# A change to a kernel

A Trainium2 kernel in raw Bass. Each change is traced through the code before it is run; then its result is given, and at the end why.

## The inputs

From the reference program:

~~~python
kernel_name = 'mk_xattn_ffn_d1_seqx_r8_5beb38'
~~~

The reference program's inputs, by name, type and shape:

~~~text
x: float32 [4, 256, 512]
ctx_1024: float32 [4, 64, 128]
mask_SxS2_ff0: float32 [256, 64]
L0_ffn_w1: float32 [1792, 512]
L0_ffn_w1_scale: float32 [14, 4]
L0_ffn_w3: float32 [1792, 512]
L0_ffn_w3_scale: float32 [14, 4]
L0_ffn_w2: float32 [512, 1792]
L0_ffn_w2_scale: float32 [4, 14]
~~~

## The kernel

This version passes the check below. Parts that the changes do not touch are left out, as marked.

~~~python
from contextlib import ExitStack
import numpy as np
import concourse.bass as bass
from concourse import mybir
F32 = mybir.dt.float32
F32R = mybir.dt.float32r
ALU = mybir.AluOpType
ACT = mybir.ActivationFunctionType
AX = mybir.AxisListType
P = 128
B, S, T, D, INTER = 4, 256, 64, 512, 1792
OCTS = D // P
GROUPS = 8
HALVES = T // 32
TB = S // 32
BLOCK = 2 * S
TILE = 128
CHUNKS = INTER // P
STEPS = B * CHUNKS
SLOTS = 3 * CHUNKS
EPS = 1e-5
SCALE = 0.25
RING = 9
H_BUFS = 3
LAG = 2
RAW = 2
ATTS = 4
EXPS = 4
def chunk_of(n):
    return n % CHUNKS if n // CHUNKS % 2 == 0 else CHUNKS - 1 - n % CHUNKS
# ... lines 31 to 46 left out
LOADS, LOAD_OF = plan_loads()
EARLY = 9
AHEAD = EARLY // 3
SCALED_BY_POOL = (1, 1)
ROUNDED_EARLY = (2, 3)
LATER = CHUNKS - RING
def piece_slots():
    at = {}
    for m in range(EARLY, 3 * CHUNKS):
        slot = m - EARLY if m < EARLY + 3 else 4 + (m - EARLY - 3) * (SLOTS - 8) // (3 * CHUNKS - EARLY - 3)
        at.setdefault(slot, []).append(divmod(m, 3))
    for k in range(CHUNKS, len(LOADS)):
        p, j = 1 + (k - CHUNKS) // LATER, (k - CHUNKS) % LATER
        for kind in range(3):
            at.setdefault(SLOTS * p + 3 * (3 + 2 * j) + 2 * kind, []).append((k, kind))
    return at
PIECES = piece_slots()
ROUNDED_BY_ACT = (0,)
def nt(b, which, j):
    return 4 * b + 2 * which + j
OCTET_AT = {OCTS * b + o: [6, SLOTS + 1, 2 * SLOTS + 1][b - 1] + 7 * o for b in range(1, B) for o in range(OCTS)}
MASKED = [q for q in OCTET_AT if q >= 2 * OCTS and q % OCTS]
SCORE = {at: q for q, at in OCTET_AT.items()}
SPREAD = {at + 2: q for q, at in OCTET_AT.items()}
SUBTRACT = {at + 2 + ((at + 2) % 3 == 1): q for q, at in OCTET_AT.items()}
WEIGHT = {at + 4: q for q, at in OCTET_AT.items()}
VALUE = {at + 5: q for q, at in OCTET_AT.items()}
NORM_AT = {(1, 0): (None, 4), (1, 1): (35, 39), (2, 0): (36, 41), (2, 1): (SLOTS + 30, SLOTS + 35),
           (3, 0): (SLOTS + 32, SLOTS + 38), (3, 1): (2 * SLOTS + 30, 2 * SLOTS + 35)}
TURN = {turn: norm for norm, (turn, back) in NORM_AT.items() if turn is not None}
BACK = {back: norm for norm, (turn, back) in NORM_AT.items()}
def masked(q):
    return q in MASKED
def build(nc, xq, xr, kd, vd, mask, sel, scales, w1, w3, w2, out):
    with ExitStack() as ctx:
        def sb(name, shape, dt=F32):
            return ctx.enter_context(nc.sbuf_tensor(name, shape, dt))
        def sem(name):
            return ctx.enter_context(nc.semaphore(name))
        xs = sb("xs", [P, OCTS, B * S])
        kt = sb("kt", [P, B, GROUPS * HALVES, 32])
        vp = sb("vp", [P, B, OCTS, 32])
        mask_split = sb("mask_split", [P, S], F32R)
        sel_p = sb("sel_p", [P, 2, HALVES, 32], F32R)
        ident = sb("ident", [P, P])
        pick_top = sb("pick_top", [P, 8])
        ones_p = sb("ones_p", [P, 2, 16])
        spare = sb("spare", [P, 2])
        nhalf = sb("nhalf", [P, 2])
        norms = 4 * B
        stat6 = sb("stat6", [P, norms, 6])
        mv = sb("mv", [P, norms, 2])
        ve = sb("ve", [P, norms])
        root = sb("root", [P, norms])
        newton = sb("newton", [P, norms, 2])
        rstd = sb("rstd", [P, norms])
        x_tok = sb("x_tok", [P, 2, D])
        xn = sb("xn", [P, OCTS, S])
        xn_hi = sb("xn_hi", [P, 2, OCTS, S], F32R)
        xn_lo = sb("xn_lo", [P, 2, OCTS, S], F32R)
# ... lines 107 to 115 left out
        inv = sb("inv", [P, 2 * TB, 2])
# ... lines 117 to 129 left out
        s_ps = ctx.enter_context(nc.psum_tensor("s_ps", [P, 4, BLOCK], F32))
        f_ps = ctx.enter_context(nc.psum_tensor("f_ps", [P, 4, BLOCK], F32))
# ... lines 132 to 141 left out
        const_pool = sem("const_pool")
# ... lines 143 to 151 left out
        scl_done = sem("scl_done")
        dve_link = sem("dve_link")
        pool_link = sem("pool_link")
        x_turned = sem("x_turned")
        ln_stat = sem("ln_stat")
        ln_root = sem("ln_root")
        ln_rstd = sem("ln_rstd")
        ln_norm = sem("ln_norm")
        x_back = sem("x_back")
        xn_done = sem("xn_done")
        xn_hi_done = sem("xn_hi_done")
        xn_lo_done = sem("xn_lo_done")
        xs_read = sem("xs_read")
        tok_done = sem("tok_done")
        top_max = sem("top_max")
        top_turned = sem("top_turned")
        rows_done = sem("rows_done")
        s_done = sem("s_done")
        masks_in = sem("masks_in")
        m_done = sem("m_done")
        sh_done = sem("sh_done")
        e_done = sem("e_done")
        mask_scaled = sem("mask_scaled")
        v_done = sem("v_done")
        a_done = sem("a_done")
# ... lines 177 to 189 left out
        FOURS = [s_ps, f_ps]
        def half_exp(j, i):
            return FOURS[j][:, :, i * S:(i + 1) * S], e[:, 2 * j + i, :, :]
        def half_out(j):
            return [s_ps[:, 2 - 2 * j + k, :] for k in range(2)]
        def t_bank(b, which, j, turned=False):
            if b == 0:
                return f_ps[:, 2 + j, :] if turned or which == 0 else s_ps[:, 2 + j, :]
            if (b, which) == (1, 0) and turned:
                return f_ps[:, j, :]
            return s_ps[:, 2 + j, :] if which == 0 else s_ps[:, j, :]
        def scaled(k, kind):
            return OCTS * (k + 1 - (kind == SCALED_BY_POOL[1] and k >= SCALED_BY_POOL[0]))
        def y_bank(b, o):
            return s_ps[:, o, 0:S] if b == B - 1 else y_ps[:, o // 2, o % 2 * S:(o % 2 + 1) * S]
        def tokens(b, j):
            return slice(b * S + j * TILE, b * S + (j + 1) * TILE)
        def key_rows(b, r, w):
            row = 32 * r + 16 * w
            return kt[row:row + 16, b, :, :], kd[b].rearrange("(w r d) x (q t) -> w r d x q t", w=2, r=4, q=4)[w, r, :, :, r, :]
        block = ctx.enter_context(nc.Block())
        @block.sync
        def _(sp):
            def load_x(b):
                for j in range(2):
                    sp.dma_start(xs[:, :, tokens(b, j)], xr[b, :, :, j * TILE:(j + 1) * TILE]).then_inc(in_x[2 * b + j], 16)
            def load_keys(b, row_tiles):
                for r in row_tiles:
                    for w in range(2):
                        dst, src = key_rows(b, r, w)
                        sp.dma_start(dst, src).then_inc(in_k[b], 16)
            def load_values(b):
                groups = vd[b].rearrange("p (o w h) c -> p o w h c", w=2, h=2)
                for w in range(2):
                    for half in range(HALVES):
                        row = 64 * w + 32 * half
                        sp.dma_start(vp[row:row + 32, b, :, :], groups[0:32, :, w, half, 0:32]).then_inc(in_v[b], 16)
            def load_weights(k):
                for kind in range(3):
                    if k >= RAW:
                        sp.wait_ge(w_lo_done[kind], k - RAW + 1)
                    sp.dma_start(w_raw[:, kind, k % RAW, :, :], [w1, w3, w2][kind][LOADS[k][0], :, :, :])\
                      .then_inc(in_w[kind][k % RAW], 16)
            def store(b):
                for half in range(2):
                    sp.wait_ge(y_taken, 2 * b + half + 1)
                    sp.dma_start(out[b // 2, :, 2 * half:2 * half + 2, b % 2 * S:b % 2 * S + S],
                                 xs[:, 2 * half:2 * half + 2, b * S:(b + 1) * S]).then_inc(out_done, 16)
            sp.dma_start(sel_raw[:, HALVES, :], sel[:, HALVES, :]).then_inc(in_ident, 16)
            load_x(0)
            sp.dma_start(mask_raw[:, :], mask).then_inc(in_mask, 16)
            sp.dma_start(sel_raw[:, 0:HALVES, 0:2 * 32], sel[:, 0:HALVES, 0:2 * 32]).then_inc(in_sel, 16)
            load_keys(0, range(2))
            sp.dma_start(scl[:, :, :, :], scales).then_inc(in_scl, 16)
            load_weights(0)
            load_weights(1)
            load_values(0)
            load_x(1)
            load_keys(1, range(4))
            load_values(1)
            for k in range(2, len(LOADS)):
                load_weights(k)
                if k in (5, 9):
                    load_x((k + 3) // 4)
                if k in (6, 10):
                    load_keys((k + 2) // 4, range(0, 2))
                if k in (7, 11):
                    load_keys((k + 1) // 4, range(2, 4))
                if k in (8, 12):
                    load_values(k // 4)
                if k >= CHUNKS and (k - CHUNKS) % LATER == RAW - 1:
                    store((k - CHUNKS) // LATER)
            for o in range(OCTS):
                sp.wait_ge(y_taken, 2 * (B - 1) + o + 1)
                sp.dma_start(out[(B - 1) // 2, :, o, (B - 1) % 2 * S:(B - 1) % 2 * S + S], xs[:, o, (B - 1) * S:B * S]).then_inc(out_done, 16)
            sp.wait_ge(out_done, 16 * (2 * (B - 1) + OCTS))
        @block.tensor
        def _(pe):
            def warm(count):
                for _ in range(count):
                    pe.matmul(s_ps[:, 0, :], zeros[:, 0:P], zeros[:, :], start=True, stop=True)
            def turn(b, which, j):
                if which == 0:
                    pe.wait_ge(in_x[2 * b + j], 16)
                    if b >= 2:
                        pe.wait_ge(a_done, OCTS * b)
                else:
                    pe.wait_ge(r_done, OCTS * (b + 1))
                dst = t_bank(b, which, j, True)
                for o in range(OCTS):
                    last = pe.transpose(dst[:, o * P:(o + 1) * P], xs[:, o, tokens(b, j)], ident[:, :])
                last.then_inc(x_turned, 1)
            def back(b, which, j):
                k = nt(b, which, j)
                pe.wait_ge(ln_norm, k + 1)
                dst = t_bank(b, which, j)
                for o in range(OCTS):
                    last = pe.transpose(dst[:, o * P:(o + 1) * P], x_tok[:, k % 2, o * P:(o + 1) * P], ident[:, :])
                last.then_inc(x_back, 1)
            select = sel_p[:, :, :, :].rearrange("p w h t -> p (w h t)")
            def keys(b, o, r):
                return kt[32 * r:32 * r + 32, b, 4 * o:4 * o + 4, :].rearrange("p x t -> p (x t)")
            def token_masks(j, banks):
                for dst in banks:
                    pe.matmul(dst.rearrange("p (o x) -> p o x", o=OCTS), mask_split[:, j * TILE:(j + 1) * TILE],
                              select.unsqueeze(1).broadcast_to([P, OCTS, P]), start=True, stop=False, skip_group_check=True)
            def token_scores(j):
                pe.wait_ge(xn_done, j + 1)
                banks = [s_ps, f_ps][j]
                for o in range(OCTS):
                    for r in range(4):
                        last = pe.matmul(banks[:, r, o * P:(o + 1) * P], xn[32 * r:32 * r + 32, o, j * TILE:(j + 1) * TILE],
                                         keys(0, o, r), start=False, stop=(o == OCTS - 1), skip_group_check=True)
                last.then_inc(tok_done, 1)
            def half_masks(j, r):
                pe.matmul(FOURS[j][:, r, :].rearrange("p (o s) -> p o s", o=OCTS), select,
                          mask_split[:, j * TILE:(j + 1) * TILE].unsqueeze(1).broadcast_to([P, OCTS, TILE]), start=True, stop=False,
                          skip_group_check=True)
            def half_rows(j):
                if j == 0:
                    pe.wait_ge(top_max, 1)
                    half_masks(0, 0)
                    half_masks(0, 1)
                pe.wait_ge(top_max, 2 + j)
                pe.transpose(FOURS[j][:, 3, 0:P], tops[:, j, :, :, :].rearrange("p r k z -> p (r k z)"), ident[:, :]).then_inc(top_turned, 1)
            def half_scores(j):
                banks = FOURS[j]
# ... lines 317 to 322 left out
                for o in range(OCTS):
                    for r in range(4):
                        last = pe.matmul(banks[:, r, o * TILE:(o + 1) * TILE], keys(0, o, r), xn[32 * r:32 * r + 32, o, at],
                                         start=False, stop=False, skip_group_check=True)
                last.then_inc(s_done, 2)
            def half_shift(j):
                if j == 0:
                    pe.wait_ge(sel_done, 1)
                at = slice(j * TILE, (j + 1) * TILE)
                for o in range(OCTS):
                    for r in range(4):
                        row = slice(32 * r, 32 * r + 32)
                        last = pe.matmul(FOURS[j][:, r, o * TILE:(o + 1) * TILE],
                                         top_sel[row, 2 * o:2 * o + 2, :].rearrange("p w t -> p (w t)"), top_rows[row, at],
                                         start=False, stop=True, skip_group_check=True)
                last.then_inc(sh_done, 2)
            def half_sums(j, i):
                pe.wait_ge(e_done, 2 if j == 0 else 3 + i)
                weights = half_exp(j, i)[1]
                sums = half_out(j)[1][:, i * S:(i + 1) * S]
                for r in range(4):
                    last = pe.matmul(sums[32 * r:32 * r + 32, :], ones_p[:, :, :].rearrange("p w d -> p (w d)"), weights[:, r, :],
                                     start=True, stop=True, skip_group_check=True)
                if i == 1:
                    last.then_inc(sums_done, 1)
            def half_values(j, i):
                if (j, i) == (0, 0):
                    pe.wait_ge(in_v[0], 16 * 4)
                weights = half_exp(j, i)[1]
                values = half_out(j)[0][:, i * S:(i + 1) * S]
                for o in range(2):
                    for r in range(4):
                        last = pe.matmul(values[32 * r:32 * r + 32, o * TILE:(o + 1) * TILE], vp[:, 0, 2 * i + o, :],
                                         weights[:, r, o * TILE:(o + 1) * TILE], start=True, stop=True, skip_group_check=True)
                last.then_inc(v_done, 1)
            def sum_turn_input(j):
                for o in range(OCTS):
                    last = pe.matmul(t_bank(0, 1, j, True)[:, o * P:(o + 1) * P], xs[:, o, tokens(0, j)], ident[:, :],
                                     start=(o == 0), stop=False, skip_group_check=True)
                last.then_inc(xs_read, 1)
            def sum_turn_attention(j):
                pe.wait_ge(a_done, 2 * j + 2)
                for o in range(OCTS):
                    last = pe.matmul(t_bank(0, 1, j, True)[:, o * P:(o + 1) * P], att[:, o, j * TILE:(j + 1) * TILE], ident[:, :],
                                     start=False, stop=(o == OCTS - 1), skip_group_check=True)
                last.then_inc(x_turned, 1)
            def scores(q):
                b, o = divmod(q, OCTS)
                if o == 0:
                    pe.wait_ge(xn_done, 2 * (b + 1))
                    pe.wait_ge(in_k[b], 16 * 8)
                if not masked(q):
                    for r in range(4):
                        if r == 3:
                            pe.wait_ge(a_done, q)
                        pe.matmul(s_ps[:, r, 0:S], select, mask_split[:, :], start=True, stop=False, skip_group_check=True)
                for r in range(4):
                    if masked(q) and r in (0, 3):
                        pe.wait_ge(masks_in, 2 * MASKED.index(q) + 1 + (r == 3))
                    last = pe.matmul(s_ps[:, r, 0:S], keys(b, o, r), xn[32 * r:32 * r + 32, o, :], start=False, stop=False,
                                     skip_group_check=True)
                last.then_inc(s_done, 1)
            def values(q):
                b, o = divmod(q, OCTS)
                if o == 0:
                    pe.wait_ge(in_v[b], 16 * 4)
                pe.wait_ge(e_done, q + 1)
                dst = s_ps[:, 3, :]
                for r in range(4):
                    pe.matmul(dst[32 * r:32 * r + 32, S:2 * S], ones_p[:, :, :].rearrange("p w d -> p (w d)"),
                              e[:, q % EXPS, r, :], start=True, stop=True)
                for r in range(4):
                    last = pe.matmul(dst[32 * r:32 * r + 32, 0:S], vp[:, b, o, :], e[:, q % EXPS, r, :], start=True, stop=True)
                last.then_inc(v_done, 1)
            def attention(slot):
                if slot in VALUE:
                    values(VALUE[slot])
                if slot in SCORE:
                    scores(SCORE[slot])
                for j in range(2):
                    if slot in TURN:
                        turn(*TURN[slot], j)
                    if slot in BACK:
                        back(*BACK[slot], j)
            def hidden_half(n, kind):
# ... lines 408 to 425 left out
                if first:
                    pe.wait_ge(xn_lo_done, 2 * (b + 1))
                    for o in range(OCTS):
                        last = pe.matmul(dst, w_hi[:, ring, kind, o, :], xn_lo[:, b % 2, o, :], start=False, stop=(o == OCTS - 1))
                last.then_inc([g_done, u_done][kind], 1)
            def output_weights(n):
                k = LOAD_OF[n]
                if k >= AHEAD:
                    pe.wait_ge(w_hi_done[2], k + 1 - AHEAD)
                pe.wait_ge(w_lo_done[2], k + 1)
                pe.wait_ge(h_hi_done, n + 1)
                pe.wait_ge(h_lo_done, n + 1)
            def output_part(n, o):
                b, ring = n // CHUNKS, LOADS[LOAD_OF[n]][1]
                hi, lo = h_hi[:, n % H_BUFS, :], h_lo[:, n % H_BUFS, :]
                y = y_bank(b, o)
                fresh = n % CHUNKS == 0 and (o % 2 == 0 or b == B - 1)
                pe.matmul(y, w_hi[:, ring, 2, o, :], hi, start=fresh, stop=False, skip_group_check=True)
                pe.matmul(y, w_hi[:, ring, 2, o, :], lo, start=False, stop=False, skip_group_check=True)
                return pe.matmul(y, w_lo[:, ring, 2, o, :], hi, start=False, stop=(n % CHUNKS == CHUNKS - 1), skip_group_check=True)
            def output_step(n):
                b = n // CHUNKS
                if n % CHUNKS == 0 and 0 < b < B - 1:
                    pe.wait_ge(y_taken, 2 * b)
                output_weights(n)
                for o in range(OCTS):
                    last = output_part(n, o)
                    if o % 2 == 1:
                        last.then_inc(y_done, 1)
            def last_outputs():
                output_weights(STEPS - 2)
                for o in range(OCTS):
                    output_part(STEPS - 2, o)
                    if o == 0:
                        output_weights(STEPS - 1)
                    output_part(STEPS - 1, o).then_inc(y_done, 1)
            def step(n):
                hidden_half(n, 0)
                if n < STEPS - CHUNKS:
                    attention(3 * n)
                hidden_half(n, 1)
                if n < STEPS - CHUNKS:
                    attention(3 * n + 1)
                if n >= LAG:
                    output_step(n - LAG)
                if n < STEPS - CHUNKS:
                    attention(3 * n + 2)
            pe.wait_ge(const_pool, 3)
            warm(7)
            pe.wait_ge(ident_done, 1)
# ... lines 476 to 488 left out
            half_rows(0)
            half_scores(0)
            half_rows(1)
            half_shift(0)
            half_scores(1)
            half_shift(1)
            for j in range(2):
                for i in range(2):
                    half_sums(j, i)
                for i in range(2):
                    half_values(j, i)
            for j in range(2):
                sum_turn_input(j)
                sum_turn_attention(j)
            for j in range(2):
                turn(1, 0, j)
            warm(6)
            back(0, 1, 0)
            back(0, 1, 1)
            warm(4)
            for n in range(STEPS):
                step(n)
            last_outputs()
        @block.vector
        def _(dve):
            links = [0]
            def after(ins):
                links[0] += 1
                ins.then_inc(dve_link, 1)
                return links[0]
            def link(ins):
                dve.wait_ge(dve_link, after(ins))
            def statistics(b, which, j):
                k = nt(b, which, j)
                dve.wait_ge(x_turned, k + 1)
                link(dve.bn_stats(stat6[:, k, :], t_bank(b, which, j, True)))
                if b > 0:
                    dve.bn_aggr(mv[:, k, :], stat6[:, k, :]).then_inc(ln_stat, 1)
                else:
                    link(dve.bn_aggr(mv[:, k, :], stat6[:, k, :]))
                    dve.tensor_scalar(ve[:, k:k + 1], mv[:, k, 1:2], EPS, None, ALU.add).then_inc(ln_stat, 1)
            def newton_of(k):
                dve.wait_ge(ln_stat, k + 1)
                dve.wait_ge(ln_root, k // 2 + 1)
                v, y, t, z = ve[:, k:k + 1], root[:, k:k + 1], newton[:, k, 0:1], newton[:, k, 1:2]
                link(dve.tensor_scalar(t, y, y, v, ALU.mult, ALU.mult))
                link(dve.tensor_scalar(z, t, -0.5, 1.5, ALU.mult, ALU.add))
                dve.tensor_scalar(rstd[:, k:k + 1], z, y, None, ALU.mult).then_inc(ln_rstd, 1)
            def normalise(b, which, j):
                k = nt(b, which, j)
                dve.wait_ge(ln_stat, k + 1)
                dve.wait_ge(ln_rstd, k + 1)
                if k >= 2:
                    dve.wait_ge(x_back, k - 1)
                dve.tensor_scalar(x_tok[:, k % 2, :], t_bank(b, which, j, True), mv[:, k, 0:1], rstd[:, k:k + 1],
                                  ALU.subtract, ALU.mult).then_inc(ln_norm, 1)
            def low_half(b, j):
                dve.wait_ge(xn_hi_done, 2 * b + j + 1)
                at = (slice(None), b % 2, slice(None), slice(j * TILE, (j + 1) * TILE))
                dve.tensor_tensor(xn_lo[at], t_bank(b, 1, j).rearrange("p (o t) -> p o t", o=OCTS), xn_hi[at].bitcast(F32),
                                  ALU.subtract).then_inc(xn_lo_done, 1)
            def token_maxima(j):
                dve.wait_ge(tok_done, j + 1)
                for r in ((slice(0, 2), slice(2, 4)) if j == 0 else (slice(0, 4),)):
                    dve.tensor_reduce(tops[:, j, r, 0, :], FOURS[j][:, r, :].rearrange("p r (z t) -> p r z t", t=T), AX.X,
                                      ALU.max).then_inc(top_max, 1)
            def half_weigh(j):
                values, sums = half_out(j)
                blocks = xn[:, 2 * j:2 * j + 2, :].rearrange("p o s -> p (o s)").rearrange("p (a c) -> p a c", c=32)
                inverse = x_tok[:, j, :]
                dve.wait_ge(sums_done, j + 1)
                link(dve.transpose(blocks, sums.rearrange("p (a c) -> p a c", c=32)))
                link(dve.reciprocal(inv[:, :, :], blocks.rearrange("p a (w d) -> p a w d", w=2)[:, :, :, 0]))
                link(dve.transpose(inverse.rearrange("p (a w d) -> p a w d", w=2, d=16),
                                   inv[:, :, :].unsqueeze(3).broadcast_to([P, 2 * TB, 2, 16])))
                dve.wait_ge(v_done, 2 * j + 2)
                dve.tensor_tensor(att[:, :, j * TILE:(j + 1) * TILE], values.rearrange("p (o t) -> p o t", o=OCTS),
                                  inverse.rearrange("p (o t) -> p o t", o=OCTS), ALU.mult).then_inc(a_done, 2)
            def maxima(q):
                dve.wait_ge(s_done, q + 1)
                link(dve.tensor_reduce(max2[:, 0, :].rearrange("p (x a) -> p x a", x=4),
                                       s_ps[:, :, 0:S].rearrange("p x (a c) -> p x a c", c=32), AX.X, ALU.max, apply_transpose=True))
                for block in range(3):
                    after(dve.tensor_reduce(max2[32 * block:32 * block + 32, 1, :],
                                            max2[32 * (block ^ 1):32 * (block ^ 1) + 32, 0, :].unsqueeze(2), AX.X, ALU.max))
                link(dve.tensor_reduce(max2[96:128, 1, :], max2[64:96, 0, :].unsqueeze(2), AX.X, ALU.max))
                link(dve.tensor_reduce(maxs[:, :], max2[:, :, :].rearrange("p k x -> p x k"), AX.X, ALU.max))
            def spread(q):
                shifted = e[:, q % EXPS, :, :]
                dve.wait_ge(v_done, q - EXPS + 1)
                link(dve.transpose(shifted.rearrange("p x (a c) -> p (x a) c", c=32), maxs[:, :].unsqueeze(2).broadcast_to([P, 32, 32])))
            def subtract(q):
                shifted = e[:, q % EXPS, :, :]
                dve.tensor_tensor(shifted, s_ps[:, :, 0:S], shifted, ALU.subtract).then_inc(m_done, 1)
            def weigh(q):
                src = s_ps[:, 3, :]
                dve.wait_ge(v_done, q + 1)
                link(dve.transpose(sums_t[:, :, :, :].rearrange("p a w d -> p a (w d)"),
                                   src[:, S:2 * S].rearrange("p (a c) -> p a c", c=32)))
                link(dve.reciprocal(inv[:, 0:TB, :], sums_t[:, :, :, 0]))
                dve.wait_ge(a_done, q)
                link(dve.transpose(rows[:, :].rearrange("p (a w d) -> p a w d", w=2, d=16),
                                   inv[:, 0:TB, :].unsqueeze(3).broadcast_to([P, TB, 2, 16])))
                dve.wait_ge(r_done, max(q - ATTS + 1, OCTS))
                dve.tensor_tensor(att[:, q % ATTS, :], src[:, 0:S], rows[:, :], ALU.mult).then_inc(a_done, 1)
            def gate(n):
                dve.wait_ge(th_done, n + 1)
                dve.scalar_tensor_tensor(out=tg[:, :], in0=th[:, :], scalar=1.0, in1=g_ps[:, 0:S], op0=ALU.add,
                                         op1=ALU.mult).then_inc(tg_done, 1)
            def hidden(n):
                dve.wait_ge(u_done, n + 1)
                dve.wait_ge(tg_done, n + 1)
                if n >= 2:
                    dve.wait_ge(h_lo_done, n - 1)
                dve.tensor_tensor(h[:, n % 2, :], tg[:, :], u_ps[:, 0:S], ALU.mult).then_inc(h_done, 1)
            def output(b):
                dve.wait_ge(r_done, OCTS * (b + 1))
                for half in range(2):
                    dve.wait_ge(y_done, 2 * CHUNKS * b + 2 * (CHUNKS - 1) + half + 1)
                    stream = xs[:, 2 * half:2 * half + 2, b * S:(b + 1) * S]
                    dve.tensor_tensor(stream, y_ps[:, half, :].rearrange("p (o t) -> p o t", o=2), stream,
                                      ALU.add).then_inc(y_taken, 1)
            def round_weights(k, kind):
                c, slot, free = LOADS[k]
                dve.wait_ge(wd_done[kind], scaled(k, kind))
                if free is not None:
                    dve.wait_ge([g_done, u_done, y_done][kind], [1, 1, 2][kind] * (free + 1))
                dve.tensor_reduce(w_hi[:, slot, kind, :, :], w_raw[:, kind, k % RAW, :, :].unsqueeze(3), AX.X,
                                  ALU.max).then_inc(w_hi_done[kind], 1)
            def early_round(m):
                k, kind = divmod(m, 3)
                dve.wait_ge(wd_done[kind], scaled(k, kind))
                dve.tensor_reduce(w_hi[:, LOADS[k][1], kind, :, :], w_raw[:, kind, k % RAW, :, :].unsqueeze(3), AX.X,
                                  ALU.max).then_inc(early_hi, 1)
# ... lines 623 to 638 left out
            def step(n):
                for third in range(3):
                    if third == 1:
                        gate(n)
                    if third == 2:
                        hidden(n)
                    if third == 0 and n % CHUNKS == LAG and n > CHUNKS:
                        output(n // CHUNKS - 1)
                    if n < STEPS - CHUNKS:
                        attention(3 * n + third)
                    for k, kind in PIECES.get(3 * n + third - 1, []):
                        if kind not in ROUNDED_BY_ACT:
                            round_weights(k, kind)
            dve.wait_ge(in_ident, 16)
            dve.tensor_reduce(ident[:, :], sel_raw[:, HALVES, :].unsqueeze(2), AX.X, ALU.max, negate=True).then_inc(ident_done, 1)
            dve.tensor_reduce(pick_top[:, :], sel_raw[:, HALVES, :].rearrange("p (r k z) -> p z r k", r=4, k=4)[:, :, :, 0], AX.X,
                              ALU.add).then_inc(pick_done, 1)
            statistics(0, 0, 0)
            statistics(0, 0, 1)
            newton_of(0)
            normalise(0, 0, 0)
            normalise(0, 0, 1)
            dve.wait_ge(const_pool, 8)
            token_maxima(0)
            token_maxima(1)
            dve.wait_ge(mask_scaled, 1)
            dve.wait_ge(top_max, 3)
            dve.tensor_scalar(f_ps[:, 0:2, :].rearrange("p r (o t) -> p (r o) t", o=OCTS),
                              mask_sums[:, TILE:2 * TILE].unsqueeze(1).broadcast_to([P, 2 * OCTS, TILE]), 1.0, None,
                              ALU.mult).then_inc(masks_half, 1)
            for m in ROUNDED_EARLY:
                early_round(m)
            half_weigh(0)
            half_weigh(1)
            statistics(0, 1, 0)
# ... lines 674 to 683 left out
            for o in range(OCTS):
                dve.wait_ge(y_done, 2 * (STEPS - LAG) + o + 1)
                stream = xs[:, o, (B - 1) * S:B * S]
                dve.tensor_tensor(stream, y_bank(B - 1, o), stream, ALU.add).then_inc(y_taken, 1)
        @block.scalar
        def _(act):
            def first_half(b, j):
                act.wait_ge(x_back, nt(b, 0, j) + 1)
                if b >= 1:
                    act.wait_ge(s_done, OCTS * b)
                act.activation(xn[:, :, j * TILE:(j + 1) * TILE], t_bank(b, 0, j).rearrange("p (o t) -> p o t", o=OCTS),
                               ACT.Copy).then_inc(xn_done, 1)
            def high_half(b, j):
                act.wait_ge(x_back, nt(b, 1, j) + 1)
                if b >= 2:
                    act.wait_ge(u_done, CHUNKS * (b - 1))
                act.activation(xn_hi[:, b % 2, :, j * TILE:(j + 1) * TILE],
                               t_bank(b, 1, j).rearrange("p (o t) -> p o t", o=OCTS), ACT.Copy).then_inc(xn_hi_done, 1)
            def exponent(q):
                act.wait_ge(m_done, q - OCTS + 1)
                act.activation(e[:, q % EXPS, :, :], e[:, q % EXPS, :, :], ACT.Exp, scale=SCALE).then_inc(e_done, 1)
            def half_exponent(j, i):
                act.wait_ge(sh_done, 2 * j + 2)
                src, dst = half_exp(j, i)
                act.activation(dst, src, ACT.Exp, scale=SCALE).then_inc(e_done, 1)
            def maximum_rows(j):
                act.wait_ge(top_turned, j + 1)
                act.activation(top_rows[:, j * TILE:(j + 1) * TILE], FOURS[j][:, 3, 0:P], ACT.Copy).then_inc(rows_done, 1)
            def early(*pieces):
                for m in pieces:
                    dequantise(*divmod(m, 3))
            def masks_of(q):
                act.wait_ge(m_done, q - OCTS)
                act.activation(s_ps[:, 0:3, 0:S], mask_sums[:, :].unsqueeze(1).broadcast_to([P, 3, S]), ACT.Copy).then_inc(masks_in, 1)
            def last_mask_of(q):
                act.wait_ge(a_done, q)
                act.activation(s_ps[:, 3, 0:S], mask_sums[:, :], ACT.Copy).then_inc(masks_in, 1)
            def dequantise(k, kind):
                raw = w_raw[:, kind, k % RAW, :, :]
                act.wait_ge(in_w[kind][k % RAW], 16 * (k // RAW + 1))
                if kind == 2 and k == 0:
                    act.wait_ge(scl_done, 1)
                for o in range(OCTS):
                    act.activation(raw[:, o, :], raw[:, o, :], ACT.Copy, scale=scl[:, LOADS[k][0], kind, o:o + 1]).then_inc(wd_done[kind], 1)
            def round_weights(k, kind):
                c, slot, free = LOADS[k]
                act.wait_ge(wd_done[kind], scaled(k, kind))
                if free is not None:
                    act.wait_ge([g_done, u_done, y_done][kind], [1, 1, 2][kind] * (free + 1))
                act.activation(w_hi[:, slot, kind, :, :], w_raw[:, kind, k % RAW, :, :], ACT.Copy).then_inc(w_hi_done[kind], 1)
            def attention(slot):
                for j in range(2):
# ... lines 736 to 747 left out
            def step(n):
                for third in range(3):
# ... lines 750 to 754 left out
                    for k, kind in PIECES.get(3 * n + third, []):
                        dequantise(k, kind)
                        if kind in ROUNDED_BY_ACT:
                            round_weights(k, kind)
                    if third == 0 and n > 0:
                        act.wait_ge(h_done, n)
                        act.activation(h_hi[:, (n - 1) % H_BUFS, :], h[:, (n - 1) % 2, :], ACT.Copy).then_inc(h_hi_done, 1)
            act.wait_ge(const_pool, 2)
            act.activation(spare[:, :], nhalf[:, :], ACT.Copy).then_inc(spare_done, 1)
            act.wait_ge(in_ident, 16)
            for r in range(2, 4):
                for w in range(2):
                    dst, src = key_rows(0, r, w)
                    act.dma_start(dst, src).then_inc(in_k[0], 16)
            act.wait_ge(in_mask, 16)
            act.activation(mask_split[:, :], mask_raw[:, :], ACT.Copy).then_inc(const_act, 1)
            act.wait_ge(in_sel, 16)
            act.activation(sel_p[:, :, :, :], sel_raw[:, 0:HALVES, 0:2 * 32].rearrange("p h (w t) -> p w h t", w=2),
                           ACT.Copy).then_inc(const_act, 1)
            first_half(0, 0)
            first_half(0, 1)
            act.activation(mask_sums[:, :], mask_raw[:, :], ACT.Copy, scale=1.0 / SCALE).then_inc(mask_scaled, 1)
            act.wait_ge(in_scl, 16)
            early(0, 1)
            maximum_rows(0)
            early(2, 3)
            maximum_rows(1)
            half_exponent(0, 0)
            half_exponent(0, 1)
            half_exponent(1, 0)
            half_exponent(1, 1)
            early(5, 6, 7, 8)
            high_half(0, 0)
            high_half(0, 1)
            for n in range(STEPS):
                step(n)
            act.wait_ge(h_done, STEPS)
            act.activation(h_hi[:, (STEPS - 1) % H_BUFS, :], h[:, (STEPS - 1) % 2, :], ACT.Copy).then_inc(h_hi_done, 1)
        @block.gpsimd
        def _(pool):
            links = [0]
            def link(ins):
                links[0] += 1
                ins.then_inc(pool_link, 1)
                pool.wait_ge(pool_link, links[0])
            def root_of(k):
                pool.wait_ge(ln_stat, k + 1)
                v, y, t, z = ve[:, k:k + 1], root[:, k:k + 1], newton[:, k, 0:1], newton[:, k, 1:2]
                if k % 2 == 0:
                    pool.tensor_tensor(y, v, nhalf[:, 0:1], ALU.pow).then_inc(ln_root, 1)
                else:
                    link(pool.tensor_tensor(y, v, nhalf[:, 0:1], ALU.pow))
                    link(pool.tensor_scalar(t, y, y, v, ALU.mult, ALU.mult))
                    link(pool.tensor_scalar(z, t, -0.5, 1.5, ALU.mult, ALU.add))
                    pool.wait_ge(ln_rstd, k)
                    pool.tensor_tensor(rstd[:, k:k + 1], y, z, ALU.mult).then_inc(ln_rstd, 1)
            def roots_of(b, which):
                k = nt(b, which, 0)
                pool.wait_ge(ln_stat, k + 2)
                v, y, t, z = ve[:, k:k + 2], root[:, k:k + 2], newton[:, k:k + 2, 0], newton[:, k:k + 2, 1]
                link(pool.tensor_scalar(v, mv[:, k:k + 2, 1], EPS, None, ALU.add))
                link(pool.tensor_tensor(y, v, nhalf[:, :], ALU.pow))
                link(pool.tensor_tensor(t, y, y, ALU.mult))
                link(pool.tensor_tensor(z, t, v, ALU.mult))
                link(pool.tensor_scalar(t, z, -0.5, 1.5, ALU.mult, ALU.add))
                pool.tensor_tensor(rstd[:, k:k + 2], y, t, ALU.mult).then_inc(ln_rstd, 2)
            def add_attention(q):
                b, o = divmod(q, OCTS)
                pool.wait_ge(a_done, q + 1)
                if o == 0:
                    pool.wait_ge(in_x[2 * b], 16)
                    pool.wait_ge(in_x[2 * b + 1], 16)
                    pool.wait_ge(x_turned, nt(b, 0, 1) + 1)
                stream = xs[:, o, b * S:(b + 1) * S]
                pool.tensor_tensor(stream, stream, att[:, q % ATTS, :], ALU.add).then_inc(r_done, 1)
            def half_add(j):
                pool.wait_ge(a_done, 2 * j + 2)
                pool.wait_ge(in_x[j], 16)
                pool.wait_ge(x_turned, j + 1)
                pool.wait_ge(xs_read, j + 1)
                stream = xs[:, :, tokens(0, j)]
                pool.tensor_tensor(stream, stream, att[:, :, j * TILE:(j + 1) * TILE], ALU.add).then_inc(r_done, 2)
            def low(k, kind):
                slot = LOADS[k][1]
                pool.wait_ge(w_hi_done[kind], k + 1 - AHEAD)
                pool.tensor_tensor(w_lo[:, slot, kind, :, :], w_raw[:, kind, k % RAW, :, :], w_hi[:, slot, kind, :, :].bitcast(F32),
                                   ALU.subtract).then_inc(w_lo_done[kind], 1)
            def early(m):
                k, kind = divmod(m, 3)
                raw = w_raw[:, kind, k % RAW, :, :]
                if (k, kind) == SCALED_BY_POOL:
                    pool.wait_ge(in_w[kind][k % RAW], 16 * (k // RAW + 1))
                    link(pool.tensor_tensor(raw, raw, scl[:, LOADS[k][0], kind, :].unsqueeze(2).broadcast_to([P, OCTS, P]), ALU.mult))
                else:
                    pool.wait_ge(wd_done[kind], scaled(k, kind))
                hi = w_hi[:, LOADS[k][1], kind, :, :]
                if m in ROUNDED_EARLY:
                    pool.wait_ge(early_hi, ROUNDED_EARLY.index(m) + 1)
                else:
                    link(pool.tensor_copy(hi, raw))
                pool.tensor_tensor(w_lo[:, LOADS[k][1], kind, :, :], raw, hi.bitcast(F32),
                                   ALU.subtract).then_inc(w_lo_done[kind], 1)
            def attention(slot):
                if slot in (5, 6):
                    half_add(slot - 5)
                if slot - 1 in TURN:
                    roots_of(*TURN[slot - 1])
                if slot - 2 in VALUE:
                    add_attention(VALUE[slot - 2])
            def low_hidden(n):
                pool.wait_ge(h_hi_done, n + 1)
                if n >= H_BUFS:
                    pool.wait_ge(y_done, 2 * (n - H_BUFS + 1))
                pool.tensor_tensor(h_lo[:, n % H_BUFS, :], h[:, n % 2, :], h_hi[:, n % H_BUFS, :].bitcast(F32),
                                   ALU.subtract).then_inc(h_lo_done, 1)
            def step(n):
                for third in range(3):
                    if third == 1 and n > 0:
                        low_hidden(n - 1)
                    if n < STEPS - CHUNKS:
                        attention(3 * n + third)
                    for k, kind in PIECES.get(3 * n + third - 2, []):
                        low(k, kind)
            pool.memset(zeros[:, :], 0.0).then_inc(const_pool, 1)
            pool.memset(nhalf[:, :], -0.5).then_inc(const_pool, 1)
            pool.memset(max2[:, :, :], 0.0).then_inc(const_pool, 1)
            pool.wait_ge(const_pool, 3)
            pool.memset(tops[:, :, :, :, :], 0.0).then_inc(const_pool, 1)
            pool.memset(ones_p[0:64, 0, :], 1.0).then_inc(const_pool, 1)
            pool.memset(ones_p[0:64, 1, :], 0.0).then_inc(const_pool, 1)
            pool.wait_ge(const_pool, 6)
            pool.memset(ones_p[64:128, 0, :], 0.0).then_inc(const_pool, 1)
            pool.memset(ones_p[64:128, 1, :], 1.0).then_inc(const_pool, 1)
            pool.wait_ge(const_pool, 8)
            pool.wait_ge(pick_done, 1)
            pool.tensor_copy(top_sel, pick_top[:, :].unsqueeze(2).broadcast_to([P, 8, T])).then_inc(sel_done, 1)
            pool.wait_ge(sel_done, 1)
            root_of(0)
            pool.wait_ge(ln_root, 1)
            pool.wait_ge(const_act, 1)
            pool.tensor_tensor(mask_split[T:P, :], mask_raw[T:P, :], mask_split[T:P, :].bitcast(F32), ALU.subtract).then_inc(mask_done, 1)
            pool.wait_ge(mask_done, 1)
            root_of(1)
            pool.wait_ge(in_scl, 16)
            pool.tensor_scalar(scl[:, :, 2, :], scl[:, :, 2, :], 0.5, None, ALU.mult).then_inc(scl_done, 1)
            for m in range(7):
                early(m)
            root_of(2)
            root_of(3)
            for m in range(7, EARLY):
                early(m)
            roots_of(1, 0)
            for n in range(STEPS):
                step(n)
            low_hidden(STEPS - 1)
def kernel(x, ctx_1024, mask_SxS2_ff0, L0_ffn_w1, L0_ffn_w1_scale, L0_ffn_w3, L0_ffn_w3_scale,
# ... lines 911 to 920 left out
        for two in range(2):
# ... lines 922 to 929 left out
    def up_weights(w):
        w = np.asarray(w).reshape(CHUNKS, P, OCTS, 2, 4, 16)
        return w.transpose(0, 4, 3, 5, 2, 1).reshape(CHUNKS, P, OCTS, P)
# ... lines 933 to 949 left out
    args = {name: nc.dram_tensor(f"{name}_dram", a.shape, F32, kind="ExternalInput").ap()
            for name, a in arrays.items()}
    args["out"] = nc.dram_tensor("out_dram", (2, P, OCTS, BLOCK), F32, kind="ExternalOutput").ap()
# ... lines 953 to 957 left out
~~~

## The check

Each version is built for the chip and then run in the instruction-level simulator with its race detector on. The run must end, and the outputs must be finite and agree with the reference within bounds. A version can fail by a data race, a semaphore race, a deadlock, NaN or inf, wrong values, a read of memory that it has not written, or a refusal by the build. The simulator fills memory that was never written with NaN and refuses most reads of bytes that still belong to an earlier tile.

## Change 1, to the kernel above

~~~diff
--- before.py
+++ after.py
@@ -91,6 +91,7 @@
         ident = sb("ident", [P, P])
         pick_top = sb("pick_top", [P, 8])
         ones_p = sb("ones_p", [P, 2, 16])
+        ones_q = sb("ones_q", [P, OCTS, 40])
         spare = sb("spare", [P, 2])
         nhalf = sb("nhalf", [P, 2])
         norms = 4 * B
@@ -161,7 +162,8 @@
         xn_done = sem("xn_done")
         xn_hi_done = sem("xn_hi_done")
         xn_lo_done = sem("xn_lo_done")
-        xs_read = sem("xs_read")
+        x_kept = sem("x_kept")
+        x_again = sem("x_again")
         tok_done = sem("tok_done")
         top_max = sem("top_max")
         top_turned = sem("top_turned")
@@ -202,6 +204,8 @@
             return OCTS * (k + 1 - (kind == SCALED_BY_POOL[1] and k >= SCALED_BY_POOL[0]))
         def y_bank(b, o):
             return s_ps[:, o, 0:S] if b == B - 1 else y_ps[:, o // 2, o % 2 * S:(o % 2 + 1) * S]
+        def kept(j):
+            return xs[:, :, 2 * S + j * TILE:2 * S + (j + 1) * TILE]
         def tokens(b, j):
             return slice(b * S + j * TILE, b * S + (j + 1) * TILE)
         def key_rows(b, r, w):
@@ -250,6 +254,8 @@
             for k in range(2, len(LOADS)):
                 load_weights(k)
                 if k in (5, 9):
+                    if k == 5:
+                        sp.wait_ge(x_again, 2)
                     load_x((k + 3) // 4)
                 if k in (6, 10):
                     load_keys((k + 2) // 4, range(0, 2))
@@ -339,10 +345,13 @@
             def half_sums(j, i):
                 pe.wait_ge(e_done, 2 if j == 0 else 3 + i)
                 weights = half_exp(j, i)[1]
-                sums = half_out(j)[1][:, i * S:(i + 1) * S]
-                for r in range(4):
-                    last = pe.matmul(sums[32 * r:32 * r + 32, :], ones_p[:, :, :].rearrange("p w d -> p (w d)"), weights[:, r, :],
-                                     start=True, stop=True, skip_group_check=True)
+                sums = half_out(j)[1][:, 0:TILE]
+                patterns = ones_q[:, :, :].rearrange("p o x -> p (o x)")
+                for o in range(2):
+                    for r in range(4):
+                        last = pe.matmul(sums[32 * r:32 * r + 32, :], patterns[:, 32 * (2 * i + o):32 * (2 * i + o + 1)],
+                                         weights[:, r, o * TILE:(o + 1) * TILE], start=(i == 0 and o == 0),
+                                         stop=(i == 1 and o == 1), skip_group_check=True)
                 if i == 1:
                     last.then_inc(sums_done, 1)
             def half_values(j, i):
@@ -355,12 +364,8 @@
                         last = pe.matmul(values[32 * r:32 * r + 32, o * TILE:(o + 1) * TILE], vp[:, 0, 2 * i + o, :],
                                          weights[:, r, o * TILE:(o + 1) * TILE], start=True, stop=True, skip_group_check=True)
                 last.then_inc(v_done, 1)
-            def sum_turn_input(j):
-                for o in range(OCTS):
-                    last = pe.matmul(t_bank(0, 1, j, True)[:, o * P:(o + 1) * P], xs[:, o, tokens(0, j)], ident[:, :],
-                                     start=(o == 0), stop=False, skip_group_check=True)
-                last.then_inc(xs_read, 1)
-            def sum_turn_attention(j):
+            def sum_turn(j):
+                pe.wait_ge(x_again, j + 1)
                 pe.wait_ge(a_done, 2 * j + 2)
                 for o in range(OCTS):
                     last = pe.matmul(t_bank(0, 1, j, True)[:, o * P:(o + 1) * P], att[:, o, j * TILE:(j + 1) * TILE], ident[:, :],
@@ -498,8 +503,7 @@
                 for i in range(2):
                     half_values(j, i)
             for j in range(2):
-                sum_turn_input(j)
-                sum_turn_attention(j)
+                sum_turn(j)
             for j in range(2):
                 turn(1, 0, j)
             warm(6)
@@ -540,6 +544,8 @@
                 dve.wait_ge(ln_rstd, k + 1)
                 if k >= 2:
                     dve.wait_ge(x_back, k - 1)
+                else:
+                    dve.wait_ge(x_kept, k + 1)
                 dve.tensor_scalar(x_tok[:, k % 2, :], t_bank(b, which, j, True), mv[:, k, 0:1], rstd[:, k:k + 1],
                                   ALU.subtract, ALU.mult).then_inc(ln_norm, 1)
             def low_half(b, j):
@@ -554,11 +560,12 @@
                                       ALU.max).then_inc(top_max, 1)
             def half_weigh(j):
                 values, sums = half_out(j)
-                blocks = xn[:, 2 * j:2 * j + 2, :].rearrange("p o s -> p (o s)").rearrange("p (a c) -> p a c", c=32)
+                blocks = xn[:, 2 * j:2 * j + 2, :].rearrange("p o s -> p (o s)")[:, 0:TILE].rearrange("p (a c) -> p a c", c=32)
                 inverse = x_tok[:, j, :]
                 dve.wait_ge(sums_done, j + 1)
-                link(dve.transpose(blocks, sums.rearrange("p (a c) -> p a c", c=32)))
-                link(dve.reciprocal(inv[:, :, :], blocks.rearrange("p a (w d) -> p a w d", w=2)[:, :, :, 0]))
+                link(dve.transpose(blocks, sums[:, 0:TILE].rearrange("p (a c) -> p a c", c=32)))
+                link(dve.reciprocal(inv[:, :, :].rearrange("p (o a) w -> p o a w", o=OCTS),
+                                    blocks.rearrange("p a (o z) -> p o a z", z=8)[:, :, :, 0:2]))
                 link(dve.transpose(inverse.rearrange("p (a w d) -> p a w d", w=2, d=16),
                                    inv[:, :, :].unsqueeze(3).broadcast_to([P, 2 * TB, 2, 16])))
                 dve.wait_ge(v_done, 2 * j + 2)
@@ -658,7 +665,7 @@
             newton_of(0)
             normalise(0, 0, 0)
             normalise(0, 0, 1)
-            dve.wait_ge(const_pool, 8)
+            dve.wait_ge(const_pool, 11)
             token_maxima(0)
             token_maxima(1)
             dve.wait_ge(mask_scaled, 1)
@@ -702,6 +709,14 @@
             def exponent(q):
                 act.wait_ge(m_done, q - OCTS + 1)
                 act.activation(e[:, q % EXPS, :, :], e[:, q % EXPS, :, :], ACT.Exp, scale=SCALE).then_inc(e_done, 1)
+            def keep(j):
+                act.wait_ge(ln_stat, j + 1)
+                act.activation(kept(j), t_bank(0, 0, j).rearrange("p (o t) -> p o t", o=OCTS), ACT.Copy).then_inc(x_kept, 1)
+            def bring_again(j):
+                if j == 0:
+                    act.wait_ge(x_kept, 2)
+                    act.wait_ge(e_done, 4)
+                act.activation(t_bank(0, 1, j, True).rearrange("p (o t) -> p o t", o=OCTS), kept(j), ACT.Copy).then_inc(x_again, 1)
             def half_exponent(j, i):
                 act.wait_ge(sh_done, 2 * j + 2)
                 src, dst = half_exp(j, i)
@@ -771,6 +786,8 @@
             act.wait_ge(in_sel, 16)
             act.activation(sel_p[:, :, :, :], sel_raw[:, 0:HALVES, 0:2 * 32].rearrange("p h (w t) -> p w h t", w=2),
                            ACT.Copy).then_inc(const_act, 1)
+            keep(0)
+            keep(1)
             first_half(0, 0)
             first_half(0, 1)
             act.activation(mask_sums[:, :], mask_raw[:, :], ACT.Copy, scale=1.0 / SCALE).then_inc(mask_scaled, 1)
@@ -783,7 +800,10 @@
             half_exponent(0, 1)
             half_exponent(1, 0)
             half_exponent(1, 1)
-            early(5, 6, 7, 8)
+            early(5)
+            bring_again(0)
+            bring_again(1)
+            early(6, 7, 8)
             high_half(0, 0)
             high_half(0, 1)
             for n in range(STEPS):
@@ -831,7 +851,6 @@
                 pool.wait_ge(a_done, 2 * j + 2)
                 pool.wait_ge(in_x[j], 16)
                 pool.wait_ge(x_turned, j + 1)
-                pool.wait_ge(xs_read, j + 1)
                 stream = xs[:, :, tokens(0, j)]
                 pool.tensor_tensor(stream, stream, att[:, :, j * TILE:(j + 1) * TILE], ALU.add).then_inc(r_done, 2)
             def low(k, kind):
@@ -880,12 +899,16 @@
             pool.memset(max2[:, :, :], 0.0).then_inc(const_pool, 1)
             pool.wait_ge(const_pool, 3)
             pool.memset(tops[:, :, :, :, :], 0.0).then_inc(const_pool, 1)
+            pool.memset(ones_q[:, :, :], 0.0).then_inc(const_pool, 1)
+            pool.wait_ge(const_pool, 5)
             pool.memset(ones_p[0:64, 0, :], 1.0).then_inc(const_pool, 1)
             pool.memset(ones_p[0:64, 1, :], 0.0).then_inc(const_pool, 1)
-            pool.wait_ge(const_pool, 6)
+            pool.memset(ones_q[0:64, :, 0:1], 1.0).then_inc(const_pool, 1)
+            pool.wait_ge(const_pool, 8)
             pool.memset(ones_p[64:128, 0, :], 0.0).then_inc(const_pool, 1)
             pool.memset(ones_p[64:128, 1, :], 1.0).then_inc(const_pool, 1)
-            pool.wait_ge(const_pool, 8)
+            pool.memset(ones_q[64:128, :, 1:2], 1.0).then_inc(const_pool, 1)
+            pool.wait_ge(const_pool, 11)
             pool.wait_ge(pick_done, 1)
             pool.tensor_copy(top_sel, pick_top[:, :].unsqueeze(2).broadcast_to([P, 8, T])).then_inc(sel_done, 1)
             pool.wait_ge(sel_done, 1)
~~~

### Trace

1. The hunks in order.
 - New SBUF `ones_q` [P, 4, 40].
 - Semaphore `xs_read` goes; `x_kept` and `x_again` come.
 - `kept(j)` names `xs` columns 512+128j to 640+128j.
 - The sync queue waits `x_again` >= 2 at k == 5 before `load_x(2)`.
 - `half_sums` writes 128 columns of one `s_ps` bank, as four accumulating patterns.
 - `sum_turn_input` goes; `sum_turn` waits `x_again`.
 - `normalise` waits `x_kept` for k < 2.
 - `half_weigh` transposes 128 columns and reshapes the reciprocal.
 - The DVE wait on `const_pool` becomes 11.
 - ACT gains `keep` and `bring_again` with their calls.
 - `half_add` loses the `xs_read` wait.
 - Pool gains three memsets and new counts.

2. `ones_q` holds 160 floats per partition, 640 bytes more. The memset counts are `zeros` 1, `nhalf` 2, `max2` 3, `tops` 4, `ones_q` zero 5, wait 5, then 6, 7 and 8, wait 8, then 9, 10 and 11, wait 11. Zero fill precedes both one-writes through the wait at 5. The two one-writes touch different partitions. Does PE read it in time? DVE does `dve.wait_ge(const_pool, 11)` before `token_maxima(0)`, and PE waits `top_max` in `half_rows`, long before `half_sums`. The early waits for 2 and 3 see the same first increments as before.

3. Are the patterns right? Flat ones stand at 0, 40, 80, 120 for partitions 0-63 and at 1, 41, 81, 121 for 64-127. Slice g covers 32g to 32g+31, so the ones fall at offsets 0/1, 8/9, 16/17 and 24/25. The last slice ends at column 128 of 160. Each pattern has rows 8g and 8g+1 nonzero and contributes zero elsewhere.

4. Does the accumulation hold? For j=0 the sums bank is `s_ps` 3, for j=1 `s_ps` 1. At i=0, o=0, each r starts its own quadrant. The Trainium skill's PSUM page says a starting matmul clears the bits over its bank and the quadrants it writes, so the four r do not disturb each other. The twelve later matmuls add on set bits. `half_values` goes to bank 2 or 0, and its starts leave the sums bank alone. Weights for octet 2i+o are columns o*128 of `e[:, 2j+i, r]`, matching g = 2i+o. The wait is still `e_done` 2, or 3+i, so the exponent has read the bank being overwritten: all of `s_ps` is read by `e_done` 2.

5. `half_weigh`: `blocks` is now [P, 4, 32]. After the 32x32 transpose, `blocks[32r+t, a, 8g+w]` is the sum for token 32a+t, octet g, half w. The reciprocal input is `p o a z` cut to z 0:2, shape [P, 4, 4, 2]; the output `inv` is [P, 16, 2] seen as [P, 4, 4, 2]. Index 4o+a is exactly the old block index (128o+32a)/32. The final transpose is untouched and still gives row 16w+d. Are zeros inverted? Only z = 0 and 1 are read, and both hold sums of exponentials. Each link has its wait.

6. `keep(j)` reads `t_bank(0, 0, j)`, `f_ps` bank 2+j, which holds the turned x. It waits `ln_stat` j+1, given after the `bn_stats` read, so ACT and DVE do not read that bank together. `normalise(0, 0, j)` then waits `x_kept` j+1. While `keep(1)` reads bank 3, DVE may normalise from bank 2: separate banks. `back(0, 0, j)` overwrites the bank only after `ln_norm`, so after the keep.

7. Could the new wait in `normalise` close a circle? ACT reaches `keep(0)` through `const_pool` 2, `in_ident`, `in_mask` and `in_sel`. The sync queue issues all those loads before its first wait. `ln_stat` 2 comes from `statistics`, ahead of `newton_of`. Pool's path to `ln_root` 1 needs `const_pool` 11, `pick_done` and `ln_stat` 1; for `root_of(1)` it needs `const_act` 1, which ACT gives before `keep`. No edge returns to `normalise`.

8. The borrowed region: columns 512 to 767 of `xs` belong to batch 2. The printed load that fills them is `load_x(2)`, since (5+3)//4 = 2, now after `sp.wait_ge(x_again, 2)`. Both increments follow the reads of `kept(0)` and `kept(1)`. Would this wait stall a load that ACT needs first? `load_weights(5)` comes before it and already needs `w_lo_done` 4, the low half of load 3, which belongs to the main steps after `bring_again` on ACT. So the wait is met already. `load_x(1)` fills 256 to 511 and does not touch it. Views defined in left-out lines cannot be checked for sharing `xs`.

9. `bring_again(j)` writes `f_ps` bank 2+j. Earlier users: the exponents read all four banks up to `e_done` 4, and ACT waits for that. PE's `half_shift(1)` is covered by `sh_done` 4; DVE's `token_maxima(1)` is covered through `top_max` 3 and PE. After that PE works in `s_ps` until `sum_turn(0)`, which waits `x_again` 1. For j=1 ACT writes bank 3 while PE may write bank 2. DVE meanwhile reads only `s_ps`. The output is fp32, four bytes wide.

10. Will `sum_turn` add or overwrite? Its first matmul has `start=False` on ACT-written data. The Trainium skill's PSUM page warns that ACT writes leave the bits alone, and that a nonzero seed survives only where the bit is set. In banks 2 and 3 the last matmuls are `half_shift(1)`: four o by 128 columns, 128 output partitions (2 × 64 stationary columns), all `start=False`. Any matmul write sets bits, so all 512 columns are set. The intervening starts are in `s_ps`: `half_sums` in banks 3 and 1, `half_values` in 2 and 0. `turn(1, 0, j)` uses `f_ps` 0 and 1 and comes later. The seed is therefore kept and attention is added.

11. Is the seed the right content? `keep` stored [token, o, feature], and `bring_again` restores that layout. `att` as stationary against `ident` yields token rows too, so the sum is the residual turned, as before. `x_turned` still counts 3 and 4 for the statistics.

12. The removed `xs_read`: it held `half_add` off until PE had read `xs` batch 0 again. That read is gone; the only other one, `turn(0, 0, j)`, is covered by `x_turned` j+1. `half_add` also keeps its `a_done` wait.

13. ACT's new order: `early(5)`, two `bring_again`, then `early(6, 7, 8)`. `early(5)` needs load 1, issued without a wait. `early(6)` needs load 2, which needs `w_lo_done[0]` 1 from Pool's `early(0)`. Pool's pieces 2 and 3 wait `early_hi`, which DVE gives before `half_weigh`. `root_of(2)` needs `ln_stat` 3, hence `sum_turn(0)`, hence `x_again` 1 and `a_done` 2, neither behind `root_of`. No cycle appears. `warm(6)` overwrites `s_ps` bank 0 only after `sum_turn(1)` has waited `a_done` 4.

14. No fault was found in the printed lines. The riskiest access is the accumulation onto the ACT-written residual in `f_ps` 2 and 3; it is closed by the `start=False` matmuls of `half_shift(1)`, which set every column's bit. What remains open is a hidden view of `xs` and the SBUF total in left-out lines. The forecast is a pass.

Verdict before the run: it passes the check (chance of passing: 86 in 100).

### Result

The version passed the check.

## Why change 1 passed

A near version failed with a data race:

~~~text
RaceCondition: Serialization hazard (Pool instruction with Q7 core 0 writing SBUF partitions 64-79 then Pool instruction with Q7 core 4 writing SBUF partitions 64-79): the earlier instruction is Pool instruction #12 and engine Pool is only synchronized with Pool instructions through #10 when the current instruction issues; two Q7 cores both reading, or both writing, the same 16 SBUF partitions at the same time can corrupt data and hang the Pool engine (seen on trn2 hardware). Make the Pool engine wait for the earlier instruction's completion before it issues the current one.
Earlier instruction:
[cut]
~~~

From that version to this one:

~~~diff
--- before.py
+++ after.py
@@ -545,4 +545,6 @@
                 if k >= 2:
                     dve.wait_ge(x_back, k - 1)
+                else:
+                    dve.wait_ge(x_kept, k + 1)
                 dve.tensor_scalar(x_tok[:, k % 2, :], t_bank(b, which, j, True), mv[:, k, 0:1], rstd[:, k:k + 1],
                                   ALU.subtract, ALU.mult).then_inc(ln_norm, 1)
@@ -664,5 +666,5 @@
             normalise(0, 0, 0)
             normalise(0, 0, 1)
-            dve.wait_ge(const_pool, 8)
+            dve.wait_ge(const_pool, 11)
             token_maxima(0)
             token_maxima(1)
@@ -709,5 +711,5 @@
                 act.activation(e[:, q % EXPS, :, :], e[:, q % EXPS, :, :], ACT.Exp, scale=SCALE).then_inc(e_done, 1)
             def keep(j):
-                act.wait_ge(x_turned, j + 1)
+                act.wait_ge(ln_stat, j + 1)
                 act.activation(kept(j), t_bank(0, 0, j).rearrange("p (o t) -> p o t", o=OCTS), ACT.Copy).then_inc(x_kept, 1)
             def bring_again(j):
@@ -898,12 +900,12 @@
             pool.wait_ge(const_pool, 3)
             pool.memset(tops[:, :, :, :, :], 0.0).then_inc(const_pool, 1)
+            pool.memset(ones_q[:, :, :], 0.0).then_inc(const_pool, 1)
+            pool.wait_ge(const_pool, 5)
             pool.memset(ones_p[0:64, 0, :], 1.0).then_inc(const_pool, 1)
             pool.memset(ones_p[0:64, 1, :], 0.0).then_inc(const_pool, 1)
-            pool.wait_ge(const_pool, 6)
+            pool.memset(ones_q[0:64, :, 0:1], 1.0).then_inc(const_pool, 1)
+            pool.wait_ge(const_pool, 8)
             pool.memset(ones_p[64:128, 0, :], 0.0).then_inc(const_pool, 1)
             pool.memset(ones_p[64:128, 1, :], 1.0).then_inc(const_pool, 1)
-            pool.memset(ones_q[:, :, :], 0.0).then_inc(const_pool, 1)
-            pool.wait_ge(const_pool, 9)
-            pool.memset(ones_q[0:64, :, 0:1], 1.0).then_inc(const_pool, 1)
             pool.memset(ones_q[64:128, :, 1:2], 1.0).then_inc(const_pool, 1)
             pool.wait_ge(const_pool, 11)
~~~

The change adds Pool memsets that overlap the same partitions from different start partitions. Pool's Q7 cores are counted from an operand's start partition. So `ones_p[64:128, ...]` has core 0 writing 64-79, while a full-height memset has core 4 there.

In the near version, `ones_q[:, :, :]` was zeroed directly after the two `ones_p[64:128, ...]` memsets, with only `pool.wait_ge(const_pool, 6)` before those. The message's core 0 then core 4 on 64-79 fits this place. The earlier instruction #12 is likely one of those two memsets; the cut message does not name the pair.

In the passing version the full zero fill follows `tops`, also full height, so each core keeps its own partitions. `pool.wait_ge(const_pool, 5)` completes it, `pool.wait_ge(const_pool, 8)` completes everything before the memsets that start at 64, and `pool.wait_ge(const_pool, 11)` completes those before the full-height `top_sel` copy.

The rule comes from the message. The Trainium skill's GPSIMD page supports it: consecutive Pool instructions are no barrier between cores.

The accumulation onto the seed in `f_ps` banks 2 and 3 also holds, by the bits that `half_shift(1)` sets. The simulator pass proves nothing about the chip.

The trace in hindsight. The forecast was right. Step 2 came nearest: it counted the waits at 5, 8 and 11 correctly, and tested zero fill against one-writes, the two one-writes against each other, and PE's read. It never asked which Q7 core writes partitions 64-79, so the real risk was closed only in part. Step 10 soundly closed the seed risk.

Step 9 is false in "DVE meanwhile reads only `s_ps`": after `x_turned` 3, `statistics(0, 1, 0)` reads `f_ps` bank 2, and no printed wait makes it follow `bring_again(1)`. That does no harm, since ACT writes bank 3.

The pass settles the doubts about the SBUF total and a view sharing `xs`, for this simulator run. Step 12 leaned on the call of `turn(0, 0, j)` in left-out lines.

To carry over. When a change adds Pool memsets over overlapping partitions with different start partitions, map each operand's Q7 cores from its start and check that a completion wait separates any two cores on the same 16 partitions.
